# A change to a kernel

A Trainium2 kernel in raw Bass. Each change is traced through the code before it is run; then its result is given, and at the end why.

## The inputs

From the reference program:

~~~python
kernel_name = 'mk_adj_ffn_d1_adj_256_29fe9d'
_drawn_inputs = setup_inputs
def setup_inputs(seed: int = 0):
    np.random.seed(seed)
    _w = jnp.asarray
    def _rec_inputs():
        import jax
        import jax.numpy as jnp
        _gk = jax.random.key(seed)
        x = -0.0005207 + 1.001 * jax.random.normal(jax.random.fold_in(_gk, 1), (8192, 256), jnp.float32)
        _a = jax.random.bernoulli(jax.random.fold_in(_gk, 2), 0.000488281, (8192, 8192))
        adj = _a.astype(jnp.int32)
        return x, adj
    x, adj = _rec_inputs()
    def _L0_gnn_setup():
        import jax, jax.numpy as jnp
        import numpy as np
        ALPHA = 0.2
        MASK_VAL = -9000000000000000.0
        key = jax.random.key(seed)
        k1, k2, k3, k4 = jax.random.split(key, 4)
        N, Fin, Fout = (8192, 256, 256)
        h = jax.random.normal(k1, (N, Fin), dtype=jnp.float32)
        adj = jax.random.randint(k2, (N, N), 0, 2, dtype=jnp.int32)
        W = jax.random.normal(k3, (Fin, Fout), dtype=jnp.float32) * 0.06
        a = jax.random.normal(k4, (2 * Fout, 1), dtype=jnp.float32) * 0.06
        return {'h': h, 'adj': adj, 'W': W, 'a': a}
    _L0_gnn_all = _L0_gnn_setup()
    _L0_gnn_in = {k: v for k, v in _L0_gnn_all.items() if k in ('W', 'a', )}
    del _L0_gnn_all
    def _L0_ffn_setup():
        import jax, jax.numpy as jnp
        import numpy as np
        B, K, D = (512, 16, 256)
        E = 32
        H = int(D * 0.25)
        key = jax.random.key(seed)
        ks = jax.random.split(key, 7)
        d_rs = D ** (-0.5)
        h_rs = H ** (-0.5)
        x = jax.random.normal(ks[0], (B, K, D), dtype=jnp.float32)
        router_w = jax.random.uniform(ks[1], (E, D), jnp.float32, -d_rs, d_rs)
        router_b = jax.random.uniform(ks[2], (E,), jnp.float32, -d_rs, d_rs)
        W1 = jax.random.uniform(ks[3], (E, D, H), jnp.float32, -h_rs, h_rs)
        b1 = jax.random.uniform(ks[4], (E, H), jnp.float32, -h_rs, h_rs)
        W2 = jax.random.uniform(ks[5], (E, H, D), jnp.float32, -d_rs, d_rs)
        b2 = jax.random.uniform(ks[6], (E, D), jnp.float32, -d_rs, d_rs)
        return {'x': x, 'router_w': router_w, 'router_b': router_b, 'W1': W1, 'b1': b1, 'W2': W2, 'b2': b2}
    _L0_ffn_all = _L0_ffn_setup()
    _L0_ffn_in = {k: v for k, v in _L0_ffn_all.items() if k in ('router_w', 'router_b', 'W1', 'b1', 'W2', 'b2', )}
    del _L0_ffn_all
    return {
        "x": x,
        "adj": adj,
        "L0_gnn_W": _L0_gnn_in["W"],
        "L0_gnn_a": _L0_gnn_in["a"],
        "L0_ffn_router_w": _L0_ffn_in["router_w"],
        "L0_ffn_router_b": _L0_ffn_in["router_b"],
        "L0_ffn_W1": _L0_ffn_in["W1"],
        "L0_ffn_b1": _L0_ffn_in["b1"],
        "L0_ffn_W2": _L0_ffn_in["W2"],
        "L0_ffn_b2": _L0_ffn_in["b2"],
    }
def setup_inputs(seed=0):
    import zlib
    import numpy as np
    out = dict(_drawn_inputs(seed))
    spreads = {}
    factors = {'L0_ffn_b1': 6.415}
    for name, (base, spread) in spreads.items():
        noise = np.random.default_rng([zlib.crc32(name.encode()), seed]).standard_normal(out[name].shape)
        drawn = base * np.exp(spread * noise) if base else spread * noise
        out[name] = jnp.asarray(drawn.astype(out[name].dtype))
    for name, factor in factors.items():
        out[name] = (out[name] * factor).astype(out[name].dtype)
    return out
~~~

## The kernel

This version passes the check below. Parts that the changes do not touch are left out, as marked.

~~~python
import concourse.bass as bass
from concourse import mybir
from collections import namedtuple
from contextlib import ExitStack
P = 128
D = 256
DH = D // P
E = 32
H = 64
ROW = 260
# ... lines 11 to 18 stand in the diff
EPS = 1e-5
# ... lines 20 to 26 stand in the diff
    ALU, ACT, AX = mybir.AluOpType, mybir.ActivationFunctionType, mybir.AxisListType
    N = x.shape[0]
    NS = N // P
    LAG = NS // GROUP
    C = N // Q
    WORDS = C // KEPT
    CAND = Q * TOP * KEPT
# ... lines 34 to 40 stand in the diff
            return ctx.enter_context(nc.sbuf_tensor(name, shape, dt))
        def ps(name, shape, dt=f32):
            return ctx.enter_context(nc.psum_tensor(name, shape, dt))
        def sem(name):
            return ctx.enter_context(nc.semaphore(name))
        ident = sb("ident", [P, P])
        ones_f = sb("ones_f", [P, P])
        ones_b = sb("ones_b", [P, P], bf16)
        before = sb("before", [P, P], bf16)
# ... lines 50 to 53 left out
        direction = sb("direction", [P, E])
# ... lines 55 to 60 stand in the diff
        w_aug = sb("w_aug", [P, DH, D + 2])
# ... lines 62 to 81 left out
        s1 = sb("s1", [P, NS])
# ... lines 83 to 88 left out
        bits = sb("bits", [P, Q * TOP, KEPT], i32)
        code = sb("code", [P, CAND])
        key = sb("key", [P, CAND])
# ... lines 92 to 104 stand in the diff
        mx = sb("mx", [P, 1])
        nmx = sb("nmx", [P, 1])
# ... lines 107 to 114 stand in the diff
        ex = sb("ex", [P, D])
# ... lines 116 to 147 left out
        flagc = sb("flagc", [P, 2])
        flag_i = sb("flag_i", [1, 2], i32)
# ... lines 150 to 158 left out
        psP = ps("psP", [P, 512])
        psW = [ps(f"psW{i}", [P, 512]) for i in range(2)]
        psO = [ps(f"psO{i}", [P, 512]) for i in range(2)]
        psT = ps("psT", [P, 512])
        psL = ps("psL", [P, 512])
        psC = ps("psC", [P, 512])
# ... lines 165 to 169 left out
        consts = sem("consts")
        v_const = sem("v_const")
# ... lines 172 to 181 left out
        v_wh = sem("v_wh")
# ... lines 183 to 187 left out
        v_top = sem("v_top")
# ... lines 189 to 199 stand in the diff
        pe_o = sem("pe_o")
# ... lines 201 to 210 left out
        sc_out = [sem(f"sc_out{i}") for i in range(2)]
        v_flag = sem("v_flag")
        pe_flag = sem("pe_flag")
# ... lines 214 to 232 left out
        y_out = [sem(f"y_out{i}") for i in range(2)]
# ... lines 234 to 240 stand in the diff
                for par in range(2):
                    step(i * 2 + par, par, i, i * 2 + par > 0, i * 2 + par + 1 < LAG)
            pair(0)
            if LAG > 4:
                with eng.Fori(1, LAG // 2 - 1) as i:
                    for par in range(2):
                        step(i * 2 + par, par, i, True, True)
# ... lines 248 to 254 stand in the diff
                for u in range(u0, u1):
# ... lines 256 to 270 left out
        DV_A = 7
# ... lines 272 to 276 left out
        TAIL = 3
# ... lines 278 to 304 left out
        def _(sp):
# ... lines 306 to 344 left out
            def step(u, par, do):
                if do.ahead:
                    load_strip(u + LAG + 1)
                if do.load:
                    load_x(u - 1, 1 - par)
# ... lines 350 to 356 stand in the diff
                def dense(t, par):
# ... lines 358 to 363 left out
                    with sp.Fori(0, NS) as b:
                        sp.wait_ge(d_v, t * DV_STRIP + NS * DV_A + 2 + b * 2 + 1)
                        sp.nop(nofuse=True)
                        sp.dma_start(G[0][:, 0, :], table[bass.ds(b * P, P), :]).then_inc(d_wh, 16)
                        sp.wait_ge(d_wh, (t * NS + b) * 16 + 16)
                        sp.nop(nofuse=True)
                    sp.wait_ge(v_post, (t + NS) * VP + 3)
# ... lines 371 to 379 stand in the diff
            sp.nop(nofuse=True)
            sp.wait_ge(pad_out, 16 * 20)
# ... lines 382 to 390 stand in the diff
                sp.wait_ge(v_y, b + 1)
                sp.nop(nofuse=True)
                sp.dma_start(xb[r][:, :], region[bass.ds(row, P), :]).then_inc(xb_in[r], 16)
            blocks_loop(sp, [(load_block, 0)])
        @block.gpsimd
        def _(pool):
# ... lines 397 to 399 left out
            pool.memset(minus_half[:, :], -0.5).then_inc(consts, 1)
            pool.wait_ge(consts, 4)
            pool.nop(nofuse=True)
            pool.affine_select(out=ident[:, :], in_=ident[:, :], compare_op=ALU.not_equal, fill=1.0, base=0,
# ... lines 404 to 409 stand in the diff
                      allow_small_or_imprecise_dtypes=True).then_inc(consts, 1)
            for tile, at, step_odd in ((region_base, 0, SPAN - 1), (direction, 1, -2),
                                       (first_block, 0, SPAN - P), (pad_shift, 0, 1 - P)):
                by_pair = SPAN if tile in (region_base, first_block) else 0
                pool.iota(tile[:, :], [[by_pair, E // 2], [step_odd, 2]], base=at, channel_multiplier=0,
                          allow_small_or_imprecise_dtypes=True).then_inc(consts, 1)
# ... lines 416 to 421 left out
            for par in range(2):
                pool.dma_start(table[N:N + 1, par * (ROW // 2):(par + 1) * (ROW // 2)],
                               pad_row[0:1, 0:ROW // 2]).then_inc(tab_out[par], 16)
            def inverse_stds(g):
                pool.wait_ge(v_var, g + 1)
# ... lines 427 to 436 stand in the diff
            def group(g, par, i, behind, ahead):
                if ahead:
                    inverse_stds(g + 1)
                pool.wait_ge(v_wh, g * GROUP + GROUP + 2)
                pool.nop(nofuse=True)
                pool.dma_start(table[bass.ds(g * GROUP * P, GROUP * P), :].rearrange("(r p) d -> p r d", p=P),
                               table_rows_sb[par][:, :, :]).then_inc(tab_out[par], 16)
            groups(pool, group)
# ... lines 445 to 452 stand in the diff
            pool.nop(nofuse=True)
            pool.wait_ge(tab_out[1], 16 + 8 * LAG)
# ... lines 455 to 457 left out
            def gather(par, k0, k1, done):
                for k in range(k0, k1):
                    pool.indirect_dma_start(
# ... lines 461 to 475 stand in the diff
                pool.wait_ge(pe_o, u + 1)
# ... lines 477 to 481 left out
            def scatter(w, par):
                pool.wait_ge(v_place, w * VE + VE + VE)
                pool.nop(nofuse=True)
                pool.indirect_dma_start(
# ... lines 486 to 494 stand in the diff
                if do.fetch:
                    gather_waits(u + 1, 1 - par)
                    gather(1 - par, 0, 2, gat)
# ... lines 498 to 511 stand in the diff
# ... lines 512 to 535 left out
        def _(act):
# ... lines 537 to 572 left out
            def transposes2(w):
                act.wait_ge(pe_t2, w + 1)
                act.wait_ge(pe_lg, w + 1)
                act.activation(xT2[:, :, :].rearrange("p h n -> p (h n)"), psT[:, 0:D], ACT.Copy).then_inc(a_x2, 1)
# ... lines 577 to 585 stand in the diff
                    attention_sum(u - 2, par)
                if do.ahead:
                    signs(u + LAG + 1, 1 - par, 1)
                if do.post:
                    elu_exp(u - 2)
                if do.ahead:
                    signs(u + LAG + 1, 1 - par, 2)
                    signs(u + LAG + 1, 1 - par, 3)
                if do.post:
                    transposes2(u - 2)
# ... lines 596 to 602 stand in the diff
                    with act.Fori(0, NS) as b:
                        act.wait_ge(d_v, t * DV_STRIP + NS * DV_A + 2 + b * 2 + 1)
                        act.activation(diag[:, 1, :], scores[:, bass.ds(b * P, P)], ACT.Exp, bias=nmx[:, 0:1],
                                       accum_out=dsum[:, bass.ds(b, 1)]).then_inc(d_a, 1)
# ... lines 607 to 632 left out
        def _(v):
# ... lines 634 to 644 left out
            v.memset(pen[:, :], 0.0)
            v.memset(mean_sb[:, :], 0.0)
# ... lines 647 to 654 stand in the diff
# ... lines 655 to 698 left out
            def decode_second(t):
                at = t * VD
                v.wait_ge(v_dec, at + 6)
                v.nop(nofuse=True)
                v.max(key16[:, TOP:K], key2[:, :]).then_inc(v_dec, 1)
            def decode_keep(t):
# ... lines 705 to 728 stand in the diff
                    v.nop(nofuse=True)
                v.bn_stats(st[:, r, :], xg[par][:, r, :]).then_inc(v_st, 1)
            def group_variances(g):
                v.wait_ge(v_st, g * 2 * GROUP + GROUP)
# ... lines 733 to 749 left out
            def prepare(g, par, i, behind, ahead):
                next_i = i if par == 0 else i + 1
                for r in range(GROUP):
# ... lines 753 to 760 left out
                    if behind and r == 3:
# ... lines 762 to 771 stand in the diff
                            search(g, par, r // 2 - 1)
# ... lines 773 to 783 left out
                v.wait_ge(v_wh, g * GROUP + GROUP + 2)
                v.tensor_copy(s2[:, bass.ds(g * GROUP, GROUP)], table_rows_sb[par][:, :, D])
                v.tensor_copy(s1[:, bass.ds(g * GROUP, GROUP)], table_rows_sb[par][:, :, D + 1]).then_inc(v_s, 1)
# ... lines 787 to 793 stand in the diff
            v.wait_ge(a_xT, 2 * NS + 4)
            v.tensor_reduce(xmean[:, :], xsum[:, :, :], AX.X, ALU.add).then_inc(v_w, 1)
# ... lines 796 to 799 left out
            decode_second(LAG - 1)
            v.wait_ge(pe_w, DH + 3)
# ... lines 802 to 845 stand in the diff
            def post_elu(w):
# ... lines 847 to 856 stand in the diff
# ... lines 857 to 891 left out
            def place_pick(w):
                v.wait_ge(v_place, w * VE + VE + 7)
                v.tensor_tensor_reduce(out=c3[:, :], in0=c2[:, :], in1=oh[:, :], scale=1.0, scalar=0.0,
                                       op0=ALU.mult, op1=ALU.add, accum_out=posf[:, :]).then_inc(v_place, 1)
            def place_position(w, par):
# ... lines 897 to 907 stand in the diff
# ... lines 908 to 915 left out
# ... lines 916 to 921 stand in the diff
                    indices(u + 1, 1 - par)
                if do.attend:
# ... lines 924 to 935 left out
                if do.search:
                    search(t, par, 1)
                if do.place:
# ... lines 939 to 946 stand in the diff
                    search(t, par, 2)
                if do.post:
                    post_elu(w)
# ... lines 950 to 956 stand in the diff
                    post_stats(w, par)
                if do.search:
# ... lines 959 to 964 stand in the diff
                    post_variance(w, par, w)
                if do.search:
# ... lines 967 to 975 left out
                if do.place:
                    place_position(y, 1 - par)
# ... lines 978 to 991 stand in the diff
            v.wait_ge(v_flag, 2)
# ... lines 993 to 1000 stand in the diff
                v.tensor_copy(count[:, :], region_base[:, :])
                v.engine_nop().then_inc(d_v, 1)
                def dense(t, par):
                    A = t * DV_STRIP + 1
                    with v.Fori(0, NS) as b:
                        at = A + b * DV_A
# ... lines 1007 to 1105 left out
        def _(pe):
            pe.sem_inc(pe_xT, 2)
# ... lines 1108 to 1115 stand in the diff
                    pe.wait_ge(v_w, fh)
                    pe.nop(nofuse=True)
                for kh in range(DH):
                    mm = pe.transpose(psT[:, kh * P:(kh + 1) * P], w_raw[:, kh, fh * P:(fh + 1) * P], ident[:, :])
# ... lines 1120 to 1138 left out
            def table_rows(s, r):
                pe.wait_ge(a_xT, 2 * s + 6)
                pe.wait_ge(v_wh, s + 1)
                pe.nop(nofuse=True)
                for h in range(DH):
# ... lines 1144 to 1158 stand in the diff
            groups(pe, group)
            pe.wait_ge(v_w, 3 * DH + 3)
            pe.wait_ge(v_wh, NS + 2)
            pe.nop(nofuse=True)
            for h in range(DH):
# ... lines 1164 to 1189 stand in the diff
                pe.nop(nofuse=True)
                for h in range(DH):
                    mm = pe.transpose(psT[:, h * P:(h + 1) * P], xn2[:, h * P:(h + 1) * P], ident[:, :])
                mm.then_inc(pe_t2, 1)
            def logits(w):
# ... lines 1195 to 1199 left out
                pe.matmul(psL[:, 0:E], ones_f[0:1, :], rb_sb[:, :], start=False, stop=True).then_inc(pe_lg, 1)
            def ranks(w):
                pe.wait_ge(v_place, w * VE + VE + 5)
# ... lines 1203 to 1223 stand in the diff
                    with pe.Fori(0, NS) as b:
                        pe.wait_ge(d_v, t * DV_STRIP + 1 + b * DV_A + 1)
                        pe.matmul(psC[:, 0:P], ones_f[:, :], diag[:, 0, :], start=True, stop=True).then_inc(d_pe, 1)
# ... lines 1227 to 1277 left out
    N = arrays["in_x"].shape[0]
# ... lines 1279 to 1283 left out
~~~

## The check

Each version is built for the chip and then run in the instruction-level simulator with its race detector on. The run must end, and the outputs must be finite and agree with the reference within bounds. A version can fail by a data race, a semaphore race, a deadlock, NaN or inf, wrong values, a read of memory that it has not written, or a refusal by the build. The simulator fills memory that was never written with NaN and refuses most reads of bytes that still belong to an earlier tile.

## Change 1, to the kernel above

~~~diff
--- before.py
+++ after.py
@@ -11,8 +11,9 @@
 Q = 4
 TOP = 8
 K = 16
-K_ALL = 10
-K_MID = 12
+KD = 5
+KT = K - KD
+GATHERS = KD + 1
 RING = 6
 KEPT = 4
 GROUP = 8
@@ -20,7 +21,7 @@
 ALPHA = 0.2
 MASK_VAL = -9000000000000000.0
 NO_TOKEN = 1.0e6
-Does = namedtuple("Does", "ahead search attend fetch load post place")
+Does = namedtuple("Does", "ahead search attend fetch prepare load post place")
 def gat_moe(nc, x, adj, gW, ga, rw, rb, W1, b1, W2, b2, out, table, region):
     f32, i32, u32 = mybir.dt.float32, mybir.dt.int32, mybir.dt.uint32
     bf16, f8 = mybir.dt.bfloat16, mybir.dt.float8e4
@@ -34,7 +35,7 @@
     SPAN = N + 2 * P
     BLOCKS = NS + E - 1
     NULL_ROW = E // 2 * SPAN
-    assert RING % 2 == 0 and BLOCKS // RING <= E and LAG % 2 == 0 and NS % (2 * GROUP) == 0 and NS >= LAG + 4 and 3 * RING <= BLOCKS <= P
+    assert RING % 2 == 0 and 2 * GROUP >= GROUP + GATHERS and BLOCKS // RING <= E and LAG % 2 == 0 and NS % (2 * GROUP) == 0 and NS >= LAG + 4 and 3 * RING <= BLOCKS <= P
     ctx = ExitStack()
     with ctx:
         def sb(name, shape, dt=f32):
@@ -55,6 +56,11 @@
         first_block = sb("first_block", [P, E])
         pad_shift = sb("pad_shift", [P, E])
         token_no = sb("token_no", [P, NS])
+        slot_no = sb("slot_no", [P, P])
+        row_code = sb("row_code", [P, P])
+        tail_no = sb("tail_no", [P, KT])
+        before_f = sb("before_f", [P, P])
+        upto_f = sb("upto_f", [P, P])
         minus_half = sb("minus_half", [P, GROUP])
         part_no = sb("part_no", [P, 1])
         pad_row = sb("pad_row", [P, ROW])
@@ -92,13 +98,23 @@
         key2 = sb("key2", [P, CAND])
         key16 = sb("key16", [P, K])
         keys = sb("keys", [P, NS, K])
-        many = sb("many", [P, 2, 2], bf16)
-        more = sb("more", [1, 2, 2])
-        more_sum = [sb(f"more_sum{i}", [1, 2]) for i in range(2)]
-        gate = sb("gate", [1, NS, 4], i32)
+        tails = sb("tails", [P, NS])
+        tail_sign = [sb(f"tail_sign{i}", [P, KT]) for i in range(2)]
+        tail_row = [sb(f"tail_row{i}", [P, KT + 3]) for i in range(2)]
+        slot_row = [sb(f"slot_row{i}", [P, KT + 3]) for i in range(2)]
+        slot_col = [sb(f"slot_col{i}", [P, KT]) for i in range(2)]
+        slot_key = sb("slot_key", [P, 1])
+        slot_pick = sb("slot_pick", [P, KT])
+        slot_s = sb("slot_s", [P, KT])
+        slot_p = sb("slot_p", [P, 1])
+        begun = sb("begun", [P, P])
+        to_slot = [sb(f"to_slot{i}", [P, P]) for i in range(2)]
+        to_row = [sb(f"to_row{i}", [P, P]) for i in range(2)]
+        most_tail = sb("most_tail", [1, 1])
         most_words = sb("most_words", [P, Q])
-        idx = [sb(f"idx{i}", [P, K], u32) for i in range(2)]
-        G = [sb(f"G{i}", [P, K, ROW]) for i in range(2)]
+        idx = [sb(f"idx{i}", [P, GATHERS], u32) for i in range(2)]
+        G_all = sb("G_all", [P, 2 * GROUP, ROW])
+        G = [G_all[:, i * GROUP:i * GROUP + GATHERS, :] for i in range(2)]
         sc = sb("sc", [P, K])
         pen = sb("pen", [P, K])
         ee = sb("ee", [P, K])
@@ -107,8 +123,8 @@
         pr = sb("pr", [P, K])
         den = sb("den", [P, 1])
         rden = [sb(f"rden{i}", [P, 1]) for i in range(2)]
-        diag = sb("diag", [P, K, P])
-        table_rows_sb = [G[0][:, i * GROUP:(i + 1) * GROUP, :] for i in range(2)]
+        diag = sb("diag", [P, 8, P])
+        table_rows_sb = [G_all[:, i * GROUP:(i + 1) * GROUP, :] for i in range(2)]
         xr = [sb(f"xr{i}", [P, D]) for i in range(2)]
         hh = sb("hh", [P, D])
         um = sb("um", [P, D])
@@ -189,11 +205,18 @@
         v_find = sem("v_find")
         v_dec = sem("v_dec")
         v_idx = sem("v_idx")
-        v_gs = sem("v_gs")
-        pe_gate = sem("pe_gate")
-        gates = sem("gates")
+        a_tail = sem("a_tail")
+        pe_ends = sem("pe_ends")
+        v_ends = sem("v_ends")
+        v_to_slot = sem("v_to_slot")
+        pe_slot = sem("pe_slot")
+        v_slot = sem("v_slot")
+        v_slot_s = sem("v_slot_s")
+        v_tail_idx = sem("v_tail_idx")
+        pe_row_s = sem("pe_row_s")
+        pe_slot_p = sem("pe_slot_p")
         gat = [sem(f"gat{i}") for i in range(2)]
-        gat_more = [sem(f"gat_more{i}") for i in range(2)]
+        null_out = sem("null_out")
         v_sm = sem("v_sm")
         a_p = sem("a_p")
         v_diag = sem("v_diag")
@@ -234,7 +257,8 @@
         VP = 8
         VE = 9
         VD = 8
-        VS = 4
+        VS = 5
+        VT = 4
         NONE_WORD = -float(_word_of_signs(0xB8B8B8B8))
         def groups(eng, step):
             def pair(i):
@@ -248,7 +272,7 @@
             if LAG > 2:
                 pair(LAG // 2 - 1)
         def does(u):
-            return Does(ahead=u + LAG + 1 < NS, search=u + LAG < NS, attend=u < NS, fetch=u + 1 < NS, load=1 <= u < NS + 1,
+            return Does(ahead=u + LAG + 1 < NS, search=u + LAG < NS, attend=u < NS, fetch=u + 1 < NS, prepare=u + 2 < NS, load=1 <= u < NS + 1,
                         post=2 <= u < NS + 2, place=3 <= u < NS + 3)
         def rounds(eng, step):
             def peeled(u0, u1):
@@ -350,7 +374,7 @@
                 if isinstance(u, int) and u >= NS - 2:
                     load_weights(u)
             rounds(sp, step)
-            sp.wait_ge(v_flag, 5)
+            sp.wait_ge(v_flag, 6)
             sp.nop(nofuse=True)
             flag = sp.value_load(flag_i[0:1, 0:1], min_val=0, max_val=4 * P)
             with sp.If(flag > 0):
@@ -371,9 +395,9 @@
                     sp.nop(nofuse=True)
                     sp.dma_start(xr[par][:, :], x[bass.ds(t * P, P), :]).then_inc(xr_in[par], 16)
                 dense_strips(sp, dense)
-                sp.wait_ge(sc_out[0], 16 + 16 * NS)
+                sp.wait_ge(sc_out[0], 16 * NS)
                 sp.nop(nofuse=True)
-                sp.wait_ge(sc_out[1], 16 + 16 * NS)
+                sp.wait_ge(sc_out[1], 16 * NS)
                 sp.nop(nofuse=True)
             pad_experts(sp, 0, 10, pad_out)
             sp.wait_ge(v_plan, PLAN_STEPS)
@@ -382,9 +406,11 @@
             sp.nop(nofuse=True)
             sp.wait_ge(pad_out_pool, 16 * (E - 20))
             sp.nop(nofuse=True)
-            sp.wait_ge(sc_out[0], 16 + 8 * NS)
+            sp.wait_ge(null_out, 16)
             sp.nop(nofuse=True)
-            sp.wait_ge(sc_out[1], 16 + 8 * NS)
+            sp.wait_ge(sc_out[0], 8 * NS)
+            sp.nop(nofuse=True)
+            sp.wait_ge(sc_out[1], 8 * NS)
             sp.nop(nofuse=True)
             def load_block(b, r, turn):
                 row = sp.value_load(plan_i[0:1, bass.ds(b, 1)], min_val=0, max_val=NULL_ROW)
@@ -404,6 +430,19 @@
                                pattern=[[-1, P]], channel_multiplier=1).then_inc(consts, 1)
             pool.affine_select(out=before[:, :], in_=ones_b[:, :], compare_op=ALU.is_gt, fill=0.0, base=0,
                                pattern=[[1, P]], channel_multiplier=-1).then_inc(consts, 1)
+            pool.affine_select(out=before_f[:, :], in_=ones_f[:, :], compare_op=ALU.is_gt, fill=0.0, base=0,
+                               pattern=[[1, P]], channel_multiplier=-1).then_inc(consts, 1)
+            pool.affine_select(out=upto_f[:, :], in_=ones_f[:, :], compare_op=ALU.is_ge, fill=0.0, base=0,
+                               pattern=[[1, P]], channel_multiplier=-1).then_inc(consts, 1)
+            pool.iota(slot_no[:, :], [[1, P]], base=0, channel_multiplier=0,
+                      allow_small_or_imprecise_dtypes=True).then_inc(consts, 1)
+            pool.iota(row_code[:, :], [[1, P]], base=1, channel_multiplier=0,
+                      allow_small_or_imprecise_dtypes=True).then_inc(consts, 1)
+            pool.iota(tail_no[:, :], [[1, KT]], base=0, channel_multiplier=0,
+                      allow_small_or_imprecise_dtypes=True).then_inc(consts, 1)
+            for par in range(2):
+                pool.iota(tail_row[par][:, KT + 2:KT + 3], [[0, 1]], base=1, channel_multiplier=1,
+                          allow_small_or_imprecise_dtypes=True).then_inc(consts, 1)
             pool.iota(code_base[:, :, :, :], [[-C, Q], [0, TOP], [-1, KEPT]], base=N, channel_multiplier=0,
                       allow_small_or_imprecise_dtypes=True).then_inc(consts, 1)
             pool.iota(expert_no[:, :], [[1, E]], base=0, channel_multiplier=0,
@@ -427,10 +466,7 @@
                 pool.nop(nofuse=True)
                 pool.tensor_tensor(rs[:, :], ve[:, :], minus_half[:, :], ALU.pow).then_inc(pl_rs, 1)
             inverse_stds(0)
-            for i, done in enumerate(sc_out + gat_more):
-                part = NULL_ROW + i * (P // 4)
-                pool.dma_start(region[part:part + P // 4, :], pad_row[0:P // 4, :]).then_inc(done, 16)
-            pool.memset(G[1][:, :, :], 0.0).then_inc(consts, 1)
+            pool.dma_start(region[NULL_ROW:NULL_ROW + P, :], pad_row[:, :]).then_inc(null_out, 16)
             last_row = pool.to_reg(N - 1)
             mean_row = pool.to_reg(N)
             last_region_row = pool.to_reg(NULL_ROW - 1)
@@ -445,8 +481,6 @@
             pool.wait_ge(v_wh, NS + 2 + 1)
             pool.nop(nofuse=True)
             pool.dma_start(table[N:N + 1, :], mean_sb[:, :]).then_inc(mean_out, 16)
-            pool.wait_ge(consts, 15)
-            pool.nop(nofuse=True)
             pool.wait_ge(v_s, LAG)
             pool.nop(nofuse=True)
             pool.wait_ge(tab_out[0], 16 + 8 * LAG)
@@ -461,15 +495,6 @@
                         out=G[par][:, k, :], out_offset=None, in_=table[:, :],
                         in_offset=bass.IndirectOffsetOnAxis(ap=idx[par][:, k:k + 1], axis=0),
                         bounds_check=mean_row if k == 0 else last_row, oob_is_err=False).then_inc(done[par], 16)
-            def gather_more(u, par):
-                pool.wait_ge(gates, u + 1)
-                pool.nop(nofuse=True)
-                above_all = pool.value_load(gate[0:1, bass.ds(u, 1), 0:1], min_val=0, max_val=1)
-                with pool.If(above_all > 0):
-                    gather(par, K_ALL, K_MID, gat_more)
-                    above_mid = pool.value_load(gate[0:1, bass.ds(u, 1), 1:2], min_val=0, max_val=1)
-                    with pool.If(above_mid > 0):
-                        gather(par, K_MID, K, gat_more)
             def gather_waits(u, par):
                 pool.wait_ge(v_idx, u + 1)
                 pool.nop(nofuse=True)
@@ -486,9 +511,13 @@
                     out=region[:, :], out_offset=bass.IndirectOffsetOnAxis(ap=posu[par][:, 0:1], axis=0),
                     in_=x1[par][:, :], in_offset=None, bounds_check=last_region_row, oob_is_err=False
                 ).then_inc(sc_out[par], 16)
+            def gather_tail(u, par):
+                pool.wait_ge(v_tail_idx, u + 1)
+                pool.nop(nofuse=True)
+                gather(par, KD, GATHERS, gat)
             gather_waits(0, 0)
-            gather(0, 0, K_ALL, gat)
-            gather_more(0, 0)
+            gather(0, 0, KD, gat)
+            gather_tail(0, 0)
             def step(u, par, do):
                 if do.post and not do.search:
                     inverse_std(u - 2, par)
@@ -498,14 +527,14 @@
                 if do.post and do.search:
                     inverse_std(u - 2, par)
                 if do.fetch:
-                    gather(1 - par, 2, 5, gat)
+                    gather(1 - par, 2, 4, gat)
                 if do.place:
                     scatter(u - 3, 1 - par)
                 if do.fetch:
-                    gather(1 - par, 5, K_ALL, gat)
-                    gather_more(u + 1, 1 - par)
+                    gather(1 - par, 4, KD, gat)
+                    gather_tail(u + 1, 1 - par)
             rounds(pool, step)
-            pool.wait_ge(v_flag, 5)
+            pool.wait_ge(v_flag, 6)
             pool.nop(nofuse=True)
             flag = pool.value_load(flag_i[0:1, 0:1], min_val=0, max_val=4 * P)
             with pool.If(flag > 0):
@@ -577,9 +606,20 @@
             def softmax_exp(u):
                 act.wait_ge(v_sm, u * VS + VS)
                 act.activation(pr[:, :], ee[:, :], ACT.Exp, bias=nmx[:, 0:1], accum_out=den[:, 0:1]).then_inc(a_p, 1)
+            def count_tail(u, par):
+                act.wait_ge(pe_slot, u + 1)
+                act.wait_ge(v_dec, u * VD + VD)
+                act.activation(tail_sign[par][:, :], keys[:, bass.ds(u, 1), KD:K].rearrange("p o k -> p (o k)"), ACT.Sign,
+                               accum_out=tails[:, bass.ds(u, 1)]).then_inc(a_tail, 1)
+                act.activation(tail_row[par][:, 0:KT], keys[:, bass.ds(u, 1), KD:K].rearrange("p o k -> p (o k)"),
+                               ACT.Copy).then_inc(a_tail, 1)
             for q in range(Q):
                 signs(LAG, 0, q)
+            for u in range(2):
+                count_tail(u, u)
             def step(u, par, do):
+                if do.prepare:
+                    count_tail(u + 2, par)
                 if do.ahead:
                     signs(u + LAG + 1, 1 - par, 0)
                 if do.post:
@@ -596,7 +636,7 @@
                 if do.attend:
                     softmax_exp(u)
             rounds(act, step)
-            act.wait_ge(v_flag, 5)
+            act.wait_ge(v_flag, 6)
             flag = act.value_load(flag_i[0:1, 0:1], min_val=0, max_val=4 * P)
             with act.If(flag > 0):
                 def dense(t, par):
@@ -647,8 +687,8 @@
             for par in range(2):
                 v.memset(x1[par][:, :], 0.0)
                 v.memset(hT[par][:, :], 1.0)
-            v.memset(more_sum[0][:, :], 16.0).then_inc(v_const, 1)
-            v.wait_ge(consts, 14)
+            v.memset(slot_s[:, :], 0.0).then_inc(v_const, 1)
+            v.wait_ge(consts, 21)
             v.tensor_copy(count[:, :], region_base[:, :]).then_inc(v_const, 1)
             for h in range(DH):
                 v.wait_ge(pe_w, h + 1)
@@ -705,24 +745,6 @@
                 at = t * VD
                 v.wait_ge(v_dec, at + 7)
                 v.tensor_copy(keys[:, bass.ds(t, 1), :], key16[:, :].unsqueeze(1)).then_inc(v_dec, 1)
-            def gate_flags(t):
-                v.wait_ge(v_dec, (t + 1) * VD + VD)
-                v.tensor_scalar(many[:, :, :], keys[:, bass.ds(t, 2), K_ALL:K_MID + 1:K_MID - K_ALL], 0.0, None,
-                                ALU.is_gt).then_inc(v_gs, 1)
-            def set_gates(t, bank):
-                at = t * 2
-                v.wait_ge(pe_gate, t + 2)
-                v.tensor_scalar(more[:, :, :].rearrange("p t k -> p (t k)"), bank[0:1, 0:4], 0.0, None,
-                                ALU.is_gt).then_inc(v_gs, 1)
-                v.wait_ge(v_gs, at + 2)
-                v.tensor_copy(gate[:, bass.ds(t, 2), 0:2], more[:, :, :])
-                v.scalar_tensor_tensor(out=more_sum[1][:, :], in0=more[:, :, 0], scalar=16.0 * (K_MID - K_ALL),
-                                       in1=more_sum[0][:, :], op0=ALU.mult, op1=ALU.add).then_inc(v_gs, 1)
-                v.wait_ge(v_gs, at + 3)
-                v.scalar_tensor_tensor(out=more_sum[0][:, :], in0=more[:, :, 1], scalar=16.0 * (K - K_MID),
-                                       in1=more_sum[1][:, :], op0=ALU.mult, op1=ALU.add).then_inc(v_gs, 1)
-                v.wait_ge(v_gs, at + 4)
-                v.tensor_copy(gate[:, bass.ds(t, 2), 2:3].rearrange("p t o -> p (t o)"), more_sum[0][:, :]).then_inc(gates, 2)
             def group_stats(g, par, i, r):
                 if r == 0:
                     v.wait_ge(xg_in[par], i * 16 + 16)
@@ -762,10 +784,6 @@
                         decode_second(g - 1)
                     if behind and r == 4:
                         decode_keep(g - 1)
-                    if behind and par == 0 and r == 5:
-                        gate_flags(g - 2)
-                    if behind and par == 0 and r == 7:
-                        set_gates(g - 2, psC)
                     if r >= 2:
                         table_rows(g, par, i, r - 2)
                         if r % 2 == 0:
@@ -787,7 +805,7 @@
             for r in range(GROUP):
                 group_stats(0, 0, 0, r)
             group_variances(0)
-            v.memset(G[0][:, :, :], 0.0)
+            v.memset(G_all[:, :, :], 0.0)
             groups(v, prepare)
             decode_words(LAG - 1)
             decode_keys(LAG - 1)
@@ -802,44 +820,66 @@
             v.tensor_copy(mean_sb[:, 0:D + 1], psW[0][0:1, 0:D + 1]).then_inc(v_wh, 1)
             v.wait_ge(v_s, LAG)
             decode_keep(LAG - 1)
-            gate_flags(LAG - 2)
-            set_gates(LAG - 2, psC)
             def indices(u, par):
                 v.wait_ge(v_dec, u * VD + VD)
-                v.tensor_scalar(idx[par][:, :], keys[:, bass.ds(u, 1), :].rearrange("p o k -> p (o k)"), -1.0, float(N),
+                v.tensor_scalar(idx[par][:, 0:KD], keys[:, bass.ds(u, 1), 0:KD].rearrange("p o k -> p (o k)"), -1.0, float(N),
                                 ALU.mult, ALU.add).then_inc(v_idx, 1)
+            def slots_of_rows(u, par):
+                v.wait_ge(pe_ends, u + 1)
+                v.tensor_copy(tail_row[par][:, KT:KT + 2], psW[0][:, 0:2]).then_inc(v_ends, 1)
+                v.wait_ge(v_ends, 2 * u + 1)
+                v.tensor_scalar(begun[:, :], slot_no[:, :], tail_row[par][:, KT:KT + 1], None, ALU.is_ge).then_inc(v_ends, 1)
+                v.wait_ge(v_ends, 2 * u + 2)
+                if not isinstance(u, int) or u >= 2:
+                    v.wait_ge(pe_slot_p, u - 1)
+                v.scalar_tensor_tensor(out=to_slot[par][:, :], in0=slot_no[:, :], scalar=tail_row[par][:, KT + 1:KT + 2],
+                                       in1=begun[:, :], op0=ALU.is_lt, op1=ALU.mult).then_inc(v_to_slot, 1)
+            def rows_of_slots(u, par):
+                at = u * VT
+                v.wait_ge(pe_slot, u + 3)
+                v.tensor_copy(slot_row[par][:, :], psW[0][:, 16:16 + KT + 3]).then_inc(v_slot, 1)
+                v.wait_ge(v_slot, at + 1)
+                v.scalar_tensor_tensor(out=slot_col[par][:, :], in0=tail_no[:, :], scalar=slot_row[par][:, KT:KT + 1],
+                                       in1=part_no[:, 0:1].to_broadcast([P, KT]), op0=ALU.add, op1=ALU.is_equal).then_inc(v_slot, 1)
+                v.tensor_scalar(to_row[par][:, :], row_code[:, :], slot_row[par][:, KT + 2:KT + 3], None,
+                                ALU.is_equal).then_inc(v_slot, 1)
+                v.wait_ge(v_slot, at + 2)
+                v.tensor_tensor_reduce(out=slot_pick[:, :], in0=slot_row[par][:, 0:KT], in1=slot_col[par][:, :], scale=1.0,
+                                       scalar=0.0, op0=ALU.mult, op1=ALU.add, accum_out=slot_key[:, :]).then_inc(v_slot, 1)
+                v.wait_ge(v_slot, at + 4)
+                v.tensor_scalar(idx[par][:, KD:KD + 1], slot_key[:, :], -1.0, float(N), ALU.mult, ALU.add).then_inc(v_tail_idx, 1)
+            def slot_scores(u, par, i16):
+                v.wait_ge(gat[par], i16)
+                v.wait_ge(pe_row_s, u)
+                v.tensor_scalar(slot_s[:, :], slot_col[par][:, :], G[par][:, KD, D:D + 1], None, ALU.mult).then_inc(v_slot_s, 1)
             def penalties(u):
                 v.tensor_scalar(pen[:, 1:K], keys[:, bass.ds(u, 1), 1:K].rearrange("p o k -> p (o k)"), 0.0,
                                 MASK_VAL / ALPHA, ALU.is_equal, ALU.mult).then_inc(v_sm, 1)
-            def load_gates(u):
-                v.wait_ge(gates, u + 1)
-                v.nop(nofuse=True)
-                more_done = v.value_load(gate[0:1, bass.ds(u, 1), 2:3], min_val=16, max_val=16 + 16 * (K - K_ALL) * NS // 2)
-                above_all = v.value_load(gate[0:1, bass.ds(u, 1), 0:1], min_val=0, max_val=1)
-                return more_done, above_all
-            def softmax(u, par, i16, more_done, above_all):
+            def softmax(u, par):
                 at = u * VS
                 v.wait_ge(v_sm, at + 1)
-                v.wait_ge(gat_more[par], more_done)
-                v.nop(nofuse=True)
-                v.wait_ge(gat[par], i16)
-                v.scalar_tensor_tensor(out=sc[:, :], in0=G[par][:, :, D], scalar=s1[:, bass.ds(u, 1)], in1=pen[:, :],
+                v.scalar_tensor_tensor(out=sc[:, 0:KD], in0=G[par][:, 0:KD, D], scalar=s1[:, bass.ds(u, 1)], in1=pen[:, 0:KD],
                                        op0=ALU.add, op1=ALU.add).then_inc(v_sm, 1)
-                v.wait_ge(v_sm, at + 2)
+                v.wait_ge(pe_row_s, u + 1)
+                v.scalar_tensor_tensor(out=sc[:, KD:K], in0=psW[1][:, 0:KT], scalar=s1[:, bass.ds(u, 1)], in1=pen[:, KD:K],
+                                       op0=ALU.add, op1=ALU.add).then_inc(v_sm, 1)
+                v.wait_ge(v_sm, at + 3)
                 v.scalar_tensor_tensor(out=ee[:, :], in0=sc[:, :], scalar=ALPHA, in1=sc[:, :],
                                        op0=ALU.mult, op1=ALU.max).then_inc(v_sm, 1)
-                v.wait_ge(v_sm, at + 3)
+                v.wait_ge(v_sm, at + 4)
                 v.tensor_reduce(nmx[:, :], ee[:, :], AX.X, ALU.max, negate=True).then_inc(v_sm, 1)
+            def weights(u, par):
                 v.wait_ge(a_p, u + 1)
                 v.reciprocal(rden[par][:, :], den[:, :])
                 v.wait_ge(pe_o, u + 2)
                 v.nop(nofuse=True)
-                def diagonals(k0, k1):
-                    return v.tensor_tensor(diag[:, k0:k1, :], ident[:, :].unsqueeze(1).to_broadcast([P, k1 - k0, P]),
-                                           pr[:, k0:k1].unsqueeze(2).to_broadcast([P, k1 - k0, P]), ALU.mult)
-                with v.If(above_all > 0):
-                    diagonals(K_ALL, K)
-                diagonals(0, K_ALL).then_inc(v_diag, 1)
+                v.tensor_tensor(diag[:, 0:KD, :], ident[:, :].unsqueeze(1).to_broadcast([P, KD, P]),
+                                pr[:, 0:KD].unsqueeze(2).to_broadcast([P, KD, P]), ALU.mult).then_inc(v_diag, 1)
+                v.wait_ge(pe_slot_p, u + 1)
+                v.tensor_tensor_reduce(out=slot_pick[:, :], in0=psW[1][:, 16:16 + KT], in1=slot_col[par][:, :], scale=1.0,
+                                       scalar=0.0, op0=ALU.mult, op1=ALU.add, accum_out=slot_p[:, :]).then_inc(v_diag, 1)
+                v.wait_ge(v_diag, 3 * u + 2)
+                v.tensor_scalar(diag[:, KD, :], to_row[par][:, :], slot_p[:, 0:1], None, ALU.mult).then_inc(v_diag, 1)
             def post_min(w):
                 v.wait_ge(a_h, w + 3)
                 v.tensor_scalar(um[:, :], hh[:, :], 0.0, None, ALU.min).then_inc(v_post, 1)
@@ -847,10 +887,11 @@
                 v.wait_ge(a_ex, w + 1)
                 v.scalar_tensor_tensor(out=el[:, :], in0=ex[:, :], scalar=-1.0, in1=hh[:, :],
                                        op0=ALU.add, op1=ALU.max).then_inc(v_post, 1)
-            def post_x1(w, par, i16):
+            def post_x1(w, par, i16, stored=None):
                 v.wait_ge(v_post, w * VP + 2 * VP + 2)
                 v.wait_ge(xr_in[par], i16)
-                v.wait_ge(sc_out[par], i16)
+                if stored is not None:
+                    v.wait_ge(sc_out[par], stored)
                 v.tensor_tensor(x1[par][:, 0:D], el[:, :], xr[par][:, :], ALU.add).then_inc(v_post, 1)
             def post_stats(w, par):
                 v.wait_ge(v_post, w * VP + 2 * VP + 3)
@@ -897,11 +938,14 @@
                 v.wait_ge(v_place, w * VE + VE + 8)
                 v.scalar_tensor_tensor(out=posu[par][:, :], in0=posf[:, :], scalar=-1.0, in1=posf[:, :],
                                        op0=ALU.mult, op1=ALU.max).then_inc(v_place, 1)
+            for u in range(2):
+                slots_of_rows(u, u)
             indices(0, 0)
+            rows_of_slots(0, 0)
             def post_all(w, par, i16, strip):
                 post_min(w)
                 post_elu(w)
-                post_x1(w, par, i16)
+                post_x1(w, par, i16, i16 - 16)
                 post_stats(w, par)
                 post_mean(w, par)
                 post_variance(w, par, strip)
@@ -916,6 +960,8 @@
                 place_position(w, par)
             def half_up(u, par):
                 return (u - par) * 8 + 16
+            def half_done(w, par):
+                return (w - par) * 8
             def step(u, par, do):
                 t, w, y = u + LAG, u - 2, u - 3
                 if do.fetch:
@@ -939,8 +985,8 @@
                     place_one_hot(y)
                 if do.search:
                     find(t, par, 1)
-                if do.attend:
-                    more_done, above_all = load_gates(u)
+                if do.fetch:
+                    rows_of_slots(u + 1, 1 - par)
                 if do.post:
                     post_min(w)
                 if do.search:
@@ -950,7 +996,7 @@
                 if do.search:
                     find(t, par, 2)
                 if do.post:
-                    post_x1(w, par, half_up(w, par))
+                    post_x1(w, par, half_up(w, par), None if isinstance(w, int) and w < 2 else half_done(w, par))
                 if do.search:
                     search(t, par, 3)
                 if do.post:
@@ -959,6 +1005,8 @@
                     find(t, par, 3)
                 if do.post:
                     post_mean(w, par)
+                if do.attend:
+                    slot_scores(u, par, half_up(u, par) * GATHERS)
                 if do.search:
                     decode_words(t)
                 if do.post:
@@ -978,14 +1026,14 @@
                 if do.search:
                     decode_second(t)
                     decode_keep(t)
-                if do.search and par:
-                    gate_flags(t - 1)
+                if do.attend:
+                    softmax(u, par)
                 if do.post:
                     post_norm(w, par)
-                if do.search and par:
-                    set_gates(t - 1, psP)
                 if do.attend:
-                    softmax(u, par, half_up(u, par) * K_ALL, more_done, above_all)
+                    weights(u, par)
+                if do.prepare:
+                    slots_of_rows(u + 2, par)
             rounds(v, step)
             v.tensor_reduce(mx[:, :], keys[:, :, K - 1], AX.X, ALU.max).then_inc(v_flag, 1)
             v.tensor_reduce(nmx[:, :], most_words[:, :], AX.X, ALU.max).then_inc(v_flag, 1)
@@ -993,8 +1041,11 @@
             v.tensor_scalar(flagc[:, 0:1], mx[:, :], 0.0, None, ALU.is_gt).then_inc(v_flag, 1)
             v.tensor_scalar(flagc[:, 1:2], nmx[:, :], NONE_WORD, None, ALU.is_gt).then_inc(v_flag, 1)
             v.wait_ge(pe_flag, 1)
-            v.tensor_copy(flag_i[0:1, 0:1], psL[0:1, 0:1]).then_inc(v_flag, 1)
+            v.tensor_reduce(most_tail[:, :], psC[0:1, 0:NS], AX.X, ALU.max).then_inc(v_flag, 1)
             v.wait_ge(v_flag, 5)
+            v.scalar_tensor_tensor(out=flag_i[0:1, 0:1], in0=most_tail[:, :], scalar=float(P), in1=psL[0:1, 0:1],
+                                   op0=ALU.is_gt, op1=ALU.add).then_inc(v_flag, 1)
+            v.wait_ge(v_flag, 6)
             flag = v.value_load(flag_i[0:1, 0:1], min_val=0, max_val=4 * P)
             with v.If(flag > 0):
                 v.wait_ge(v_place, NS * VE + VE)
@@ -1108,8 +1159,9 @@
             pe.sem_inc(pe_wh, 2)
             pe.sem_inc(pe_o, 2)
             pe.sem_inc(pe_lg, 1)
+            pe.sem_inc(pe_slot, 2)
             pe.wait_ge(const_in, 16 * 5)
-            pe.wait_ge(consts, 14)
+            pe.wait_ge(consts, 21)
             pe.nop(nofuse=True)
             for fh in range(DH):
                 if fh:
@@ -1144,15 +1196,9 @@
                     mm = pe.matmul(psW[r % 2][:, 0:D + 2], xT[r % 2][:, h, :], w_aug[:, h, :],
                                    start=(h == 0), stop=(h == DH - 1))
                 mm.then_inc(pe_wh, 1)
-            def gate_rows(t, bank):
-                pe.wait_ge(v_gs, t * 2 + 1)
-                pe.matmul(bank[0:1, 0:4], ones_b[:, 0:1], many[:, :, :].rearrange("p t k -> p (t k)"),
-                          start=True, stop=True).then_inc(pe_gate, 2)
             def group(g, par, i, behind, ahead):
                 for r in range(GROUP):
                     transposes(g * GROUP + r, r)
-                    if behind and par == 0 and r == 6:
-                        gate_rows(g - 2, psC)
                     if r:
                         table_rows(g * GROUP + r - 1, r - 1)
                 table_rows(g * GROUP + GROUP - 1, GROUP - 1)
@@ -1164,26 +1210,44 @@
                 mm = pe.matmul(psW[0][0:1, 0:D + 2], xmean[:, h:h + 1], w_aug[:, h, :],
                                start=(h == 0), stop=(h == DH - 1))
             mm.then_inc(pe_w, 1)
-            gate_rows(LAG - 2, psC)
-            def weighted_sum(u, par):
-                pe.wait_ge(gates, u + 1)
+            pe.wait_ge(v_wh, NS + 3)
+            def tail_ends(u):
+                pe.wait_ge(a_tail, 2 * u + 1)
+                if not isinstance(u, int) or u:
+                    pe.wait_ge(v_ends, 2 * u - 1)
                 pe.nop(nofuse=True)
-                above_all = pe.value_load(gate[0:1, bass.ds(u, 1), 0:1], min_val=0, max_val=1)
-                pe.wait_ge(v_diag, u + 1)
+                pe.matmul(psW[0][:, 0:1], before_f[:, :], tails[:, bass.ds(u, 1)], start=True, stop=True)
+                pe.matmul(psW[0][:, 1:2], upto_f[:, :], tails[:, bass.ds(u, 1)], start=True, stop=True).then_inc(pe_ends, 1)
+            def tail_slots(u, par):
+                pe.wait_ge(v_to_slot, u + 1)
+                pe.wait_ge(a_tail, 2 * u + 2)
+                if not isinstance(u, int) or u:
+                    pe.wait_ge(v_slot, u * VT - VT + 1)
+                pe.nop(nofuse=True)
+                pe.matmul(psW[0][:, 16:16 + KT + 3], to_slot[par][:, :], tail_row[par][:, :], start=True, stop=True
+                          ).then_inc(pe_slot, 1)
+            def tail_scores(u, par):
+                pe.wait_ge(v_slot_s, u + 1)
+                if not isinstance(u, int) or u:
+                    pe.wait_ge(v_sm, u * VS - VS + 3)
+                pe.nop(nofuse=True)
+                pe.matmul(psW[1][:, 0:KT], to_row[par][:, :], slot_s[:, :], start=True, stop=True).then_inc(pe_row_s, 1)
+            def tail_weights(u, par):
+                pe.wait_ge(a_p, u + 1)
+                if not isinstance(u, int) or u:
+                    pe.wait_ge(v_diag, u * 3 - 1)
+                pe.nop(nofuse=True)
+                pe.matmul(psW[1][:, 16:16 + KT], to_slot[par][:, :], pr[:, KD:K], start=True, stop=True).then_inc(pe_slot_p, 1)
+            def weighted_sum(u, par, prepare):
+                pe.wait_ge(v_diag, 3 * u + 1)
                 pe.wait_ge(a_h, u + 1)
                 pe.nop(nofuse=True)
-                def products(k0, k1):
-                    for k in range(k0, k1):
-                        mm = pe.matmul(psO[par][:, 0:D], diag[:, k, :], G[par][:, k, 0:D],
-                                       start=(k == 0), stop=(k == K_ALL - 1))
-                    return mm
-                products(0, 1)
-                with pe.If(above_all > 0):
-                    products(K_ALL, K_MID)
-                    above_mid = pe.value_load(gate[0:1, bass.ds(u, 1), 1:2], min_val=0, max_val=1)
-                    with pe.If(above_mid > 0):
-                        products(K_MID, K)
-                products(1, K_ALL).then_inc(pe_o, 1)
+                for k in range(KD):
+                    pe.matmul(psO[par][:, 0:D], diag[:, k, :], G[par][:, k, 0:D], start=(k == 0), stop=False)
+                if prepare:
+                    tail_slots(u + 2, par)
+                pe.wait_ge(v_diag, 3 * u + 3)
+                pe.matmul(psO[par][:, 0:D], diag[:, KD, :], G[par][:, KD, 0:D], start=False, stop=True).then_inc(pe_o, 1)
             def post_transposes(w):
                 pe.wait_ge(v_post, w * VP + 2 * VP + 8)
                 pe.wait_ge(a_x2, w + 1)
@@ -1203,21 +1267,30 @@
                 pe.matmul(psC[:, 0:E], before[:, :], oh[:, :], start=True, stop=True)
                 pe.matmul(psC[:, E:2 * E], ones_b[:, :], oh[:, :], start=True, stop=True).then_inc(pe_cum, 1)
             pe.wait_ge(v_w, 3 * DH + 1)
+            for u in range(2):
+                tail_ends(u)
+            for u in range(2):
+                tail_slots(u, u)
             def step(u, par, do):
+                if do.prepare:
+                    tail_ends(u + 2)
                 if do.place:
                     ranks(u - 3)
-                if do.search and par:
-                    gate_rows(u - 1 + LAG, psP)
+                if do.attend:
+                    tail_scores(u, par)
                 if do.post:
                     post_transposes(u - 2)
                     logits(u - 2)
                 if do.attend:
-                    weighted_sum(u, par)
+                    tail_weights(u, par)
+                if do.attend:
+                    weighted_sum(u, par, do.prepare)
             rounds(pe, step)
             pe.wait_ge(v_flag, 4)
             pe.matmul(psL[0:1, 0:1], flagc[:, 0:1], ones_f[:, 0:1], start=True, stop=False)
-            pe.matmul(psL[0:1, 0:1], flagc[:, 1:2], ones_f[:, 0:1], start=False, stop=True).then_inc(pe_flag, 1)
-            pe.wait_ge(v_flag, 5)
+            pe.matmul(psL[0:1, 0:1], flagc[:, 1:2], ones_f[:, 0:1], start=False, stop=True)
+            pe.matmul(psC[0:1, 0:NS], ones_f[:, 0:1], tails[:, :], start=True, stop=True).then_inc(pe_flag, 1)
+            pe.wait_ge(v_flag, 6)
             flag = pe.value_load(flag_i[0:1, 0:1], min_val=0, max_val=4 * P)
             with pe.If(flag > 0):
                 def dense(t, par):
~~~

### Trace

1. Hunks in order.
 - Constants: `KD = 5`, `KT = 11`, `GATHERS = 6`; `Does` gains `prepare`.
 - Tiles: tail and slot tiles added, `diag` shrinks to 8 slots, `G` becomes two windows of `G_all`.
 - Semaphores: the gates go; `a_tail`, `pe_ends`, `v_ends`, `v_to_slot`, `pe_slot`, `v_slot`, `v_slot_s`, `v_tail_idx`, `pe_row_s`, `pe_slot_p`, `null_out` arrive; `VS = 5`, `VT = 4`.
 - SP: `v_flag` 6, `sc_out` bases lose 16, `null_out` wait.
 - Pool: seven more constants, one null-row store, `gather_tail`.
 - ACT: `count_tail`.
 - Vector: `slots_of_rows`, `rows_of_slots`, `slot_scores`, split softmax, `weights`, new flag.
 - PE: `tail_ends`, `tail_slots`, `tail_scores`, `tail_weights`, using psW[0], psW[1] and psC.

2. Constants. Pool adds 2 `affine_select`, 3 iotas and 2 `tail_row` iotas: 7, and 14 + 7 = 21, as Vector and PE now wait. The `consts` 15 wait served the dropped `G[1]` memset. `v.memset(G_all...)` covers all 16 slots before `groups(v, prepare)`. `slot_s` takes over the `v_const` increment of `more_sum[0]`. The memset of `ones_f` is in left-out lines. Closed on printed lines.

3. Windows. G[0] is slots 0..5, G[1] is 8..13, disjoint. `table_rows_sb` uses 0..7 and 8..15. Gathers start after both `tab_out` totals and `v_s` LAG, so table rows are stored and read first. Entries skipped by bounds keep finite bytes. SBUF shrinks overall: G loses about 16 KiB per partition and `diag` 4 KiB.

4. Mathematics of the tail. `before_f` gives start, `upto_f` end. With rows having 2, 0, 1 tail keys, starts are 0, 2, 2 and ends 2, 2, 3; `to_slot[row, slot]` is 1 for slots 0, 1 (row 0) and 2 (row 2). `tail_slots` copies keys, start, end and row+1 into each slot. `slot_col` is one where t + start equals the partition, so slot 1 picks t = 1. Unassigned slots get zeros: key 0 gives index N, beyond `last_row`, so the gather skips; row code 0 matches no `row_code` 1..128, so `to_row` is zero. `tail_scores` returns s2 to [row, t], `tail_weights` carries pr to slots, and `diag[:, KD, :]` scatters by row. Right.

5. Is 128 slots enough? Row degrees average 8192 × 0.000488 = 4; the excess over 5 averages about 0.4, so about 52 per strip, spread about 11. An overflow would set the flag: `most_tail > 128` added to psL. `v_flag` runs 1, 2, 3, 4, most_tail 5, flag 6, matching every wait. psC[0:1, 0:64] follows `v_flag` 4, after the last psC read, and `pe_flag` is on the last of the three matmuls.

6. Counts in softmax. Per strip `v_sm`: penalties 1, head 2, tail 3, ee 4, nmx 5; `softmax_exp` waits 5u+5. `tail_scores(u)` waits 5(u-1)+3, the psW[1] read. `v_diag`: head 3u+1, slot_p 3u+2, tail 3u+3; `tail_weights(u)` waits 3u-1, the previous slot_p read. `gat`: u = 2 waits (16+16)×6 = 192, two strips of six gathers. All agree.

7. Deadlock? First trips: `pe.sem_inc(pe_slot, 2)` lets `count_tail(0)` and (1) pass at 1 and 2. PE `tail_ends(0)`, (1) (v_ends 1), then `tail_slots(0)` needs `v_to_slot` 1, and `tail_slots(1)` needs `v_slot` 1, from `rows_of_slots(0)` waiting `pe_slot` 3. Open. Step u: `tail_ends(u+2)` needs v_ends 2u+3 from step u-1; `count_tail(u+2)` needs `pe_slot` u+3, done in step u-2. `tail_scores(u)` needs `slot_scores(u)`, which needs gathers issued in Pool step u-1. PE's `post_transposes(u-2)` stands after `tail_scores`, and `post_norm` now follows `softmax(u)`, so the order agrees. ACT's `transposes2(u-2)` precedes `softmax_exp(u)`, which feeds `tail_weights(u)`; `tail_slots(u+2)` inside `weighted_sum` needs Vector's `slots_of_rows(u+2)`, after `weights(u)`, whose PE needs are already met. Last trips drop `prepare` on ACT, PE and Vector together. No cycle.

8. Reused buffers. `tail_row[par]` is rewritten after `tail_slots` two strips back (`pe_slot` u+3). `to_slot[par]` waits `pe_slot_p` u-1, its last reader. `to_row[1-par]` was last read by PE in the final product of strip u-1; is that finished when step u rewrites it? That product reads `diag`, not `to_row`; `tail_scores(u-1)` did, and `softmax(u-1)` waited on it. `slot_s` waits `pe_row_s` u. `pr` is rewritten after Vector saw `pe_slot_p`. `diag` waits `pe_o` u+2.

9. Stores. `sc_out[par]` at (w-par)×8 is exactly the scatters up to w-2; w below 2 needs none. The dense total of 16·NS is 8·NS twice. Null rows are one 128-row store awaited by SP.

10. PSUM banks. psW[1]: `tail_scores(u)` follows `v_slot_s` u+1, issued after the previous `weights` read; `tail_weights(u)` follows `a_p`, after the softmax read. Closed. psW[0]: `tail_slots(u+2)` follows `slots_of_rows(u+2)`, after every earlier read. But is `tail_ends(u+2)`, writing columns 0:2, ordered against `rows_of_slots(u+1)`, reading 16:30 of the same bank? It waits `a_tail` 2u+5 and v_ends 2u+3; the read waits only `pe_slot` u+4. Neither printed wait orders the pair. The Trainium skill's PSUM page says a PE write and a VectorE read of one bank and quadrant collide even on disjoint columns.

11. Does that pair meet in time? PE issues `tail_ends` as it enters step u, two one-column matmuls; ACT's count stands at the head of its own step. Vector has the indices, penalties, two searches and two finds, or the place work, before its read. No bytes are shared. At step 0 Vector likewise has searches first. So a real overlap looks unlikely, though not excluded by a wait.

12. Legality. Each Vector instruction has at most one PSUM tensor; PE outputs are fp32 within a bank; pointer scalars are fp32 [P, 1]. PSUM reads start at element-aligned columns.

13. Weighing. Values, counts and cycles close. The riskiest access is the psW[0] read beside `tail_ends`; bytes are disjoint and issue positions keep them well apart, so the line `pe.wait_ge(v_ends, 2 * u - 1)` protects the bytes and only a strict bank-order check would object. A pass is the more likely forecast.

Verdict before the run: it passes the check (chance of passing: 66 in 100).

### Result

The version failed with a data race.

~~~text
PsumBankConflict: PSUM bank conflict (core 0): DVE READ(psW0) and the earlier PE WRITE(psW0) both use PSUM bank 1, partitions 0-31, and nothing orders them: the earlier instruction is PE instruction #273 and engine DVE is only synchronized with PE instructions through #272.
Prior Instruction I-7672 :  PE Matmult out=[dt.float32@psW0_set+16:[[512, 128], [1, 14]]] in=[dt.float32@tail_row0_set:[[14, 128], [1, 14]], dt.float32@to_slot0_set:[[128, 128], [1, 128]]] start_tensor_calc=True stop_tensor_calc=True tile_size=(128, 128) tile_position=(0, 0)  update:S[pe_slot]++1
Current Instruction I-4347 : DVE TensorCopy wait:S[pe_ends]>=2 out=[dt.float32@tail_row1_set+11:[[14, 128], [1, 2]]] in=[dt.float32@psW0_set:[[512, 128], [1, 2]]]  update:S[v_ends]++1
~~~

## Trying a fix

Bank 1 is psW[0]. The earlier instruction, PE #273, is `tail_slots(0)`, writing columns 16:30 from `to_slot0`; the current one is the `tensor_copy` of `slots_of_rows(1)`, reading 0:2 after `pe_ends>=2`, through PE #272. The change's opening loops let `tail_slots(0)` start at `v_to_slot` 1, given by `slots_of_rows(0)`, before strip 1's ends are read. Disjoint columns still share a bank. A repair must hold that write until `v_to_slot` 2. Step 10's pair is the same slip: `tail_ends(u + 2)` is not ordered after `rows_of_slots(u + 1)`. Calling it after `tail_scores(u, par)` orders it, because Vector gives `v_slot_s` u+1 after that read. Waiting at the head of the PE step instead would put `ranks` behind Vector's read, past left-out place lines.

~~~diff
--- before.py
+++ after.py
@@ -1270,13 +1270,14 @@
             for u in range(2):
                 tail_ends(u)
+            pe.wait_ge(v_to_slot, 2)
             for u in range(2):
                 tail_slots(u, u)
             def step(u, par, do):
-                if do.prepare:
-                    tail_ends(u + 2)
                 if do.place:
                     ranks(u - 3)
                 if do.attend:
                     tail_scores(u, par)
+                if do.prepare:
+                    tail_ends(u + 2)
                 if do.post:
                     post_transposes(u - 2)
~~~

Every psW[0] write now follows the reads before it: `tail_slots(0)` waits for both opening copies, and `tail_ends(u + 2)` stands behind `v_slot_s` u+1. No cycle is added: `slots_of_rows(1)` needs only `pe_ends` 2, and `slots_of_rows(u + 2)` ends Vector's step, after `slot_scores(u)`. No count or space changes. The psW[1] accesses are ordered through `v_slot_s` and `a_p`. The remaining risk is a second fault in the long change or its left-out lines. Chance of passing: 80 in 100.

The patched version passed the check.

The run confirms that both orders together pass the check; it does not test either hunk alone, and the patched version was not run on a chip. The patch cures the fault. It orders more than the reads need: `tail_slots(0)` waits for strip 1's `to_slot`, where `v_ends` 3 would order the read, so "must hold that write until `v_to_slot` 2" above was too strict. `tail_ends(u + 2)` waits behind `v_slot_s`, so behind strip u's gathers. The packed psW[0] layout stays.

## Why change 1 failed

The rule that decides the case goes by bank and partitions, not by columns: a PE write and a Vector read of one PSUM bank need an order even where they share no byte. The message states it so, and the Trainium skill's PSUM page gives it per bank and 32-partition quadrant. Before the change the gate sums had psC or psP, and none of these tail products were packed into psW[0].

A chip could be harmed: the increment that frees the write comes from the Vector instruction just before the read, and the PSUM page measured wrong read data and error 1004 on such overlaps, disjoint columns included. An overlap here was not run.

The trace in hindsight. Step 10 stopped short: "`tail_slots(u+2)` follows `slots_of_rows(u+2)`, after every earlier read." That holds in the loop, but the opening calls, where `tail_slots(0)` is not ordered with the read in `slots_of_rows(1)`, were not checked. Step 7 had listed the opening PE order but used it only for deadlock.

Step 10 then found a sibling, `tail_ends(u+2)` against `rows_of_slots(u+1)`, with no printed wait ordering it, and cited the bank rule. Step 11 dropped it because an overlap "looks unlikely", and step 13 rested on `v_ends`, which protects the bytes and not the bank. Its "only a strict bank-order check would object" is false too, since a chip raises an error when such accesses overlap. The missing order was itself the finding. The message does not name that sibling; the patched version orders it by calling `tail_ends` after `tail_scores`.

To carry over. When several values share one PSUM bank, check every access by one engine against every access by another to the same bank and 32-partition quadrant for an order through waits, in the prologue as well as the loop; disjoint columns or distance in time is not an order.
